# A change to a kernel

A Trainium2 kernel in raw Bass. Each change is traced through the code before it is run; then its result is given, and at the end why.

## The inputs

From the reference program:

~~~python
kernel_name = 'mk_adj_resnorm_d4_adj_r2_501ec7'
~~~

The reference program's inputs, by name, type and shape:

~~~text
x: float32 [128, 64, 384]
adj: float32 [128, 64, 64]
L0_gnn_Wl: float32 [2, 384, 384]
L0_gnn_bl: float32 [2, 384]
L0_gnn_Ws: float32 [2, 384, 384]
L0_gnn_bs: float32 [2, 384]
L0_gnn_Wr: float32 [2, 384, 384]
L0_gnn_br: float32 [2, 384]
L0_gnn_ln_w: float32 [2, 384]
L0_gnn_ln_b: float32 [2, 384]
L1_gnn_Wq: float32 [384, 384]
L1_gnn_Wk: float32 [384, 384]
L1_gnn_Wv: float32 [384, 384]
L1_gnn_bv: float32 [384]
L1_gnn_Wo: float32 [384, 384]
L1_gnn_bo: float32 [384]
L2_gnn_Wq: float32 [384, 384]
L2_gnn_bq: float32 [384]
L2_gnn_Wk: float32 [384, 384]
L2_gnn_bk: float32 [384]
L2_gnn_Wv: float32 [384, 384]
L2_gnn_bv: float32 [384]
L2_gnn_beta: float32 []
L3_gnn_W_left: float32 [2, 384, 384]
L3_gnn_W_right: float32 [2, 384, 384]
L3_gnn_W_lin: float32 [2, 384, 384]
L3_gnn_b_lin: float32 [2, 384]
L3_gnn_ln_a: float32 [2, 384]
L3_gnn_ln_b: float32 [2, 384]
~~~

## The kernel

This version passes the check below. Parts that the changes do not touch are left out, as marked.

~~~python
import concourse.bass as bass
from concourse import mybir
from contextlib import ExitStack
import numpy as np
def four_graph_layers(nc, x, adj, adj_t, weights, vectors, beta, out):
    fp32 = mybir.dt.float32
    fp32r = mybir.dt.float32r
    ALU = mybir.AluOpType
    ACT = mybir.ActivationFunctionType
    AX = mybir.AxisListType
    GRAPHS, N, D = x.shape
    P = 2 * N
    PAIRS = GRAPHS // 2
    C = D // P
    HEADS, HD = 12, 32
    HPC = P // HD
# ... lines 17 to 20 left out
    SCALE = {2: float(D) ** -0.5, 3: float(HD) ** -0.5}
    DIGCN, ATTN, REL = (0, 1), (2, 3), (4, 5)
    ALL = DIGCN + ATTN + REL
    MATS = [(0, 3), (3, 3), (6, 4), (10, 3), (13, 3), (16, 3)]
    VECS = [(0, 5), (5, 5), (10, 2), (12, 3), (15, 3), (18, 3)]
# ... lines 26 to 30 left out
    with ctx:
        def sb(name, shape, dt=fp32):
            return ctx.enter_context(nc.sbuf_tensor(name, shape, dt))
# ... lines 34 to 38 left out
        TARGET = [h0, x1, x2, x3, h3, out_t]
# ... lines 40 to 42 left out
        vec = sb("vec", [P, 2, 5, D])
        beta_col = sb("beta_col", [P, 1])
        beta_scaled = sb("beta_scaled", [P, 1])
        ident = sb("ident", [P, P])
# ... lines 47 to 54 left out
        xt_hi = sb("xt_hi", [P, 2, C, P], fp32r)
# ... lines 56 to 64 left out
        delta = sb("delta", [P, 2, P])
        dsum = sb("dsum", [P, 2, 1])
        denom = sb("denom", [P, 2, 1])
        rinv = sb("rinv", [P, 2, 1])
        delta3 = sb("delta3", [P, 2, 3, P])
        stats = sb("stats", [P, 2, 6])
# ... lines 71 to 77 stand in the diff
        zmv = sb("zmv", [P, 2, 2])
        zln = sb("zln", [P, 2, 3])
        fin = sb("fin", [P, 2, D])
# ... lines 81 to 83 left out
        addend = sb("addend", [P, 2, N])
        add_a = sb("add_a", [P, 2, N])
        add_b = sb("add_b", [P, 2, N])
        scores = sb("scores", [P, HEADS, N])
        shifted = sb("shifted", [P, HEADS, N])
        top = sb("top", [P, 2, HEADS])
        biggest = sb("biggest", [P, 2, HEADS])
        nonzero = sb("nonzero", [P, 2, HEADS])
        probs = sb("probs", [P, HEADS, P])
# ... lines 93 to 104 left out
        masked_u = sb("masked_u", [P, 2, 2, P])
# ... lines 106 to 111 stand in the diff
                self.sem = ctx.enter_context(nc.semaphore(name))
                self.passes = passes
            def upto(self, p, t):
                return self.sem, t + (self.passes.index(p) * PAIRS + 1)
# ... lines 116 to 119 left out
            def upto(self, p, t, b):
                done = self.passes.index(p) * (PAIRS // 2)
                return self.sems[b], (t - b) * (8 * self.n) + 16 * self.n * (done + 1)
# ... lines 123 to 127 left out
        stored = Loads("stored", ALL)
# ... lines 129 to 136 left out
        pool_waits = ctx.enter_context(nc.semaphore("pool_waits"))
        dve_waits = ctx.enter_context(nc.semaphore("dve_waits"))
        sp_waits = ctx.enter_context(nc.semaphore("sp_waits"))
        xt_ready = Count("xt_ready", ALL)
        xt_hi_ready = Count("xt_hi_ready", ALL)
        xt_lo_ready = Count("xt_lo_ready", ALL)
        GRAPH = DIGCN + REL
        u_ready = Count("u_ready", GRAPH)
        logits_ready = Count("logits_ready", GRAPH)
        masked_u_ready = Count("masked_u_ready", REL)
# ... lines 147 to 152 left out
        delta_t_ready = Count("delta_t_ready", GRAPH)
        delta_parts_ready = Count("delta_parts_ready", GRAPH)
        value_ready = [Count(f"value_ready{m}", GRAPH if m == 0 else DIGCN) for m in range(3)]
        value_kept = [Count(f"value_kept{m}", GRAPH if m == 0 else DIGCN) for m in range(3)]
        ctx_ready = Count("ctx_ready", GRAPH)
        ctx_stats = Count("ctx_stats", GRAPH)
        ctx_mean = Count("ctx_mean", GRAPH)
# ... lines 160 to 168 stand in the diff
        m_kept = [Count(f"m_kept{m}", REL) for m in range(2)]
        mt_ready = Count("mt_ready", REL)
        m_hi_ready = Count("m_hi_ready", REL)
        m_lo_ready = Count("m_lo_ready", REL)
# ... lines 173 to 183 left out
        v_kept = Count("v_kept", ATTN)
        addend_parts = Count("addend_parts", (3,))
# ... lines 186 to 198 stand in the diff
        hinv_ready = Count("hinv_ready", ATTN)
# ... lines 200 to 206 left out
        NORMED = (1, 2, 3, 5)
        z_ready = Count("z_ready", NORMED)
# ... lines 209 to 213 left out
        fin_ready = Count("fin_ready", ALL)
        def past(t, n):
            return not isinstance(t, int) or t >= n
# ... lines 217 to 232 left out
        def _(sp):
# ... lines 234 to 246 left out
            for p in ALL:
                if p:
                    end_pass(sp, p - 1, 0)
                def body(s, b, live, p=p):
# ... lines 251 to 276 left out
                    if live(2) and p in NORMED:
                        t = s - 2
                        if past(t, 2):
                            if p == 2:
                                sp.wait_ge(*res_biased.upto(p, t - 2)).then_inc(sp_waits, 1)
# ... lines 282 to 287 stand in the diff
        def _(pe):
            def three(outp, l_hi, l_lo, r_hi, r_lo):
# ... lines 290 to 303 left out
            def token_major(outp, p, m, b, src_hi=xt_hi, src_lo=xt_lo):
                w = p % 2
                return three(outp, lambda c: src_hi[:, b, c], lambda c: src_lo[:, b, c],
                             lambda c: w_hi[:, w, m, c], lambda c: w_lo[:, w, m, c])
# ... lines 308 to 331 left out
            def value(p, t, b, m):
                if past(t, 1):
                    pe.wait_ge(*value_kept[m].upto(p, t - 1))
                token_major(bank[:, m, 0:D], p, m, b).then_inc(value_ready[m].sem, 1)
            def transpose_delta(p, t, b):
# ... lines 337 to 351 stand in the diff
                                            start=(m == 0), stop=(m == parts - 1))
                last.then_inc(ctx_ready.sem, 1)
            def attention(p):
# ... lines 355 to 365 left out
                def transpose_qk(t):
                    for bk, slot, kept, ready in ((Q_BANK, 0, q_kept, qt_ready), (K_BANK, 1, k_kept, kt_ready)):
                        pe.wait_ge(*kept.upto(p, t))
                        for c in range(C):
                            last = nc.tensor.transpose(bank[:, bk, c * P:(c + 1) * P],
# ... lines 371 to 378 stand in the diff
                        last.then_inc(probs_t_ready[c].sem, 1)
                def mix(t, b):
# ... lines 381 to 393 left out
                def score(t):
                    pe.wait_ge(*q_lo_ready.upto(p, t))
                    pe.wait_ge(*kb_lo_ready.upto(p, t))
                    for c in range(C):
                        if past(t, 1):
                            pe.wait_ge(*probs_t_kept[c].upto(p, t - 1))
# ... lines 400 to 406 stand in the diff
                        pe.wait_ge(*heads_ready.upto(p, t + 1))
                    token_major(bank[:, V_BANK, 0:D], p, 3, b, ht_hi, ht_lo).then_inc(proj_ready.sem, 1)
                def transpose_heads(t):
# ... lines 410 to 415 left out
                    last.then_inc(ht_ready.sem, 1)
                def body(s, b, live):
# ... lines 418 to 431 stand in the diff
                        project(s - 3, o)
# ... lines 433 to 435 left out
            def relational(p):
                def body(s, b, live):
                    o = 1 - b
# ... lines 439 to 453 stand in the diff
                    if live(1):
# ... lines 455 to 461 stand in the diff
                        transpose_delta(p, s - 2, b)
                    if live(1):
# ... lines 464 to 473 stand in the diff
# ... lines 474 to 482 left out
        def _(act):
            def take_hi(p, t, b):
                act.wait_ge(*xt_ready.upto(p, t))
                if past(t, 2):
                    if p in DIGCN:
                        act.wait_ge(*value_ready[2].upto(p, t - 2))
                    elif p in ATTN:
# ... lines 490 to 499 stand in the diff
            def take_weights(p, k):
# ... lines 501 to 509 stand in the diff
                if p in NORMED:
                    act.wait_ge(*zln_shift.upto(p, t))
                    act.wait_ge(*z_mean.upto(p, t))
                    nc.scalar.activation(fin[:, b], z[:, b], ACT.Identity, bias=zln[:, b, 2:3],
                                         scale=zln[:, b, 1:2]).then_inc(fin_ready.sem, 1)
                else:
                    act.wait_ge(*offset.upto(p, t))
                    nc.scalar.activation(fin[:, b], y_b[:, b], ACT.Relu).then_inc(fin_ready.sem, 1)
            def exponentials(p, t, b):
# ... lines 519 to 521 left out
                if p in DIGCN:
                    if past(t, 2):
                        act.wait_ge(*denom_ready.upto(p, t - 2))
                    nc.scalar.activation(expo[:, b], logits[:, b], ACT.Exp, bias=low[:, b], scale=-1.0,
                                         accum_out=expsum[:, b]).then_inc(exp_ready.sem, 1)
# ... lines 527 to 552 stand in the diff
                def keep_qk(t):
                    for slot, (ready, kept, bk) in enumerate(((q_ready, q_kept, Q_BANK), (k_ready, k_kept, K_BANK))):
                        act.wait_ge(*ready.upto(p, t))
                        if past(t, 1):
# ... lines 557 to 573 stand in the diff
                    act.wait_ge(*kt_ready.upto(p, t))
                    for r in range(HPC):
                        rows = slice(r * HD, (r + 1) * HD)
                        last = nc.scalar.activation(kb_hi[rows, :, r],
                                                    bank[rows, K_BANK, 0:D].rearrange("p (c j) -> p c j", c=C),
                                                    ACT.Copy)
                        if r % 2:
                            last.then_inc(kb_hi_ready[r // 2].sem, 1)
                def keep_probs_t(t, b, c):
                    act.wait_ge(*probs_t_ready[c].upto(p, t))
                    if past(t, 2):
                        act.wait_ge(*mixed_ready.upto(p, t - 2))
                    nc.scalar.activation(
                        probs_t[:, b, c * HPC:(c + 1) * HPC].rearrange("p h i -> p (h i)"),
                        bank[:, c, :], ACT.Copy).then_inc(probs_t_kept[c].sem, 1)
                def take_heads(t, b):
                    act.wait_ge(*ht_ready.upto(p, t))
                    if past(t, 2):
                        act.wait_ge(*proj_ready.upto(p, t - 2))
                    nc.scalar.activation(ht_hi[:, b].rearrange("p c i -> p (c i)"), xt_ps, ACT.Copy
# ... lines 594 to 625 stand in the diff
                            act.wait_ge(*m_ready[m].upto(p, t))
                            if past(t, 1):
# ... lines 628 to 635 stand in the diff
                        take_hi(p, s, b)
                    if live(2):
                        t = s - 2
# ... lines 639 to 645 stand in the diff
                        act.wait_ge(*mt_ready.upto(p, t))
# ... lines 647 to 656 stand in the diff
                take_weights(0, k)
            for p in ALL:
                if p:
                    end_pass(act, p - 1, 0)
                (digcn if p in DIGCN else attention if p in ATTN else relational)(p)
# ... lines 662 to 668 stand in the diff
# ... lines 669 to 676 left out
            def mask_and_sum(p, t, b):
                dve.wait_ge(*exp_ready.upto(p, t))
# ... lines 679 to 685 stand in the diff
                dve.wait_ge(*delta_ready.upto(p, t))
                if p in DIGCN:
# ... lines 688 to 694 left out
                nc.vector.reciprocal(rinv[:, b], denom[:, b]).then_inc(rinv_ready.sem, 1)
            def ctx_moments(p, t, b):
                dve.wait_ge(*ctx_ready.upto(p, t))
# ... lines 698 to 705 stand in the diff
                dve.wait_ge(*z_stats.upto(p, t))
                if past(t, 2):
                    dve.wait_ge(*zln_shift.upto(p, t - 2)).then_inc(dve_waits, 1)
                nc.vector.bn_aggr(zmv[:, b], zstats[:, b]).then_inc(z_mean.sem, 1)
            def residual(p, t, b):
                dve.wait_ge(*offset.upto(p, t))
                dve.wait_ge(*res_loaded.upto(p, t, b))
                if past(t, 2):
                    dve.wait_ge(*fin_ready.upto(p, t - 2))
                nc.vector.scalar_tensor_tensor(out=z[:, b], in0=y_b[:, b], scalar=0.0, in1=res[:, b],
                                               op0=ALU.max, op1=ALU.add).then_inc(z_ready.sem, 1)
                z_moments(p, t, b)
            def keep_value(p, t, b, m, bk, bias):
                dve.wait_ge(*value_ready[m].upto(p, t))
                if past(t, 2):
                    dve.wait_ge(*ctx_ready.upto(p, t - 2))
                nc.vector.tensor_tensor(values[:, b, m * D:(m + 1) * D], bank[:, bk, 0:D],
                                        vec[:, p % 2, bias], ALU.add).then_inc(value_kept[m].sem, 1)
            def digcn(p):
                def body(s, b, live):
                    o = 1 - b
                    if live(1):
                        t = s - 1
                        dve.wait_ge(*u_ready.upto(p, t))
                        if past(t, 2):
                            dve.wait_ge(*exp_ready.upto(p, t - 2)).then_inc(dve_waits, 1)
                        nc.vector.tensor_tensor_reduce(
                            out=logits[:, o], in0=bank[:, Q_BANK, 0:P], in1=other_graph[:, :],
# ... lines 734 to 747 stand in the diff
                        dve.wait_ge(*delta_t_ready.upto(p, t))
                        if past(t, 2):
                            dve.wait_ge(*ctx_ready.upto(p, t - 2))
# ... lines 751 to 755 left out
            def attention(p):
                def keep_qk(t):
                    for slot, (ready, kept, bk) in enumerate(((q_ready, q_kept, Q_BANK), (k_ready, k_kept, K_BANK))):
                        dve.wait_ge(*ready.upto(p, t))
                        if past(t, 1):
                            dve.wait_ge(*kt_ready.upto(p, t - 1))
                        nc.vector.tensor_tensor(plain[:, slot], bank[:, bk, 0:D], vec[:, p % 2, 1 + slot], ALU.add
                                                ).then_inc(kept.sem, 1)
                def keep_v(t, b):
# ... lines 765 to 767 left out
                    nc.vector.tensor_tensor(
                        v_aug[:, b, 0:HEADS * VS].rearrange("p (h d) -> p h d", h=HEADS)[:, :, 0:HD],
                        bank[:, V_BANK, 0:D].rearrange("p (h d) -> p h d", h=HEADS),
# ... lines 771 to 777 stand in the diff
# ... lines 778 to 781 left out
                def take_q(t):
                    dve.wait_ge(*q_hi_ready.upto(p, t))
                    nc.vector.tensor_tensor(q_lo.rearrange("p c i -> p (c i)"), bank[:, Q_BANK, 0:D],
                                            q_hi.rearrange("p c i -> p (c i)").bitcast(fp32), ALU.subtract
                                            ).then_inc(q_lo_ready.sem, 1)
                def keep_probs_t(t, b, c):
                    dve.wait_ge(*probs_t_ready[c].upto(p, t))
                    if past(t, 2):
                        dve.wait_ge(*mixed_ready.upto(p, t - 2))
                    nc.vector.tensor_copy(probs_t[:, b, c * HPC:(c + 1) * HPC].rearrange("p h i -> p (h i)"),
                                          bank[:, c, :]).then_inc(probs_t_kept[c].sem, 1)
                def take_k(t):
                    for r in range(HPC):
                        if r % 2 == 0:
                            dve.wait_ge(*kb_hi_ready[r // 2].upto(p, t))
                        rows = slice(r * HD, (r + 1) * HD)
                        last = nc.vector.tensor_tensor(kb_lo[rows, :, r],
                                                       bank[rows, K_BANK, 0:D].rearrange("p (c j) -> p c j", c=C),
                                                       kb_hi[rows, :, r].bitcast(fp32), ALU.subtract)
                    last.then_inc(kb_lo_ready.sem, 1)
                def divide(t, b):
# ... lines 803 to 815 left out
                    elif past(t, 1):
                        dve.wait_ge(*z_ready.upto(p, t - 1))
                    nc.vector.tensor_tensor(heads[:, :].rearrange("p (h d) -> p h d", h=HEADS),
                                            mixed[:, :, 0:HD],
# ... lines 820 to 837 stand in the diff
                        largest(s - 2, b)
                    if live(1):
# ... lines 840 to 849 stand in the diff
# ... lines 850 to 872 left out
            def relational(p):
                def body(s, b, live):
                    o = 1 - b
                    if live(2):
# ... lines 877 to 884 left out
                        dve.wait_ge(*masked_u_ready.upto(p, t))
                        if past(t, 2):
                            dve.wait_ge(*exp_ready.upto(p, t - 2))
# ... lines 888 to 908 stand in the diff
# ... lines 909 to 916 left out
        def _(pool):
# ... lines 918 to 960 left out
            def ctx_scale(p, t, b):
# ... lines 962 to 969 stand in the diff
                    pool.wait_ge(*ln_step[0].upto(p, t)).then_inc(pool_waits, 1)
                    nc.gpsimd.tensor_scalar(at[1], at[0], 1e-12, None, ALU.add).then_inc(ln_step[1].sem, 1)
# ... lines 972 to 975 left out
                else:
# ... lines 977 to 983 left out
                    nc.gpsimd.tensor_scalar(at[3], at[2], 1e-3, None, ALU.add).then_inc(ln_extra[0].sem, 1)
                    pool.wait_ge(*ln_extra[0].upto(p, t))
                    nc.gpsimd.tensor_tensor(at[4], at[3], minus_one[:, :], ALU.pow).then_inc(ln_extra[1].sem, 1)
# ... lines 987 to 1014 stand in the diff
# ... lines 1015 to 1017 left out
                    if live(1):
# ... lines 1019 to 1023 left out
                        nc.gpsimd.tensor_tensor(umask[:, o, 0], edges[:, o], triangle[:, 0], ALU.mult
                                                ).then_inc(umask_low_ready.sem, 1)
# ... lines 1026 to 1035 stand in the diff
                    o = 1 - b
                    if live(1):
# ... lines 1038 to 1044 stand in the diff
                        else:
                            nc.gpsimd.tensor_scalar(add_a[:, o], edges_c[:, o], 0.0, -1.0, ALU.is_gt, ALU.add
# ... lines 1047 to 1056 left out
                    if live(3) and p == 2:
                        t = s - 3
                        pool.wait_ge(*res_loaded.upto(p, t, o))
                        if past(t, 2):
                            pool.wait_ge(*z_ready.upto(p, t - 2))
                        nc.gpsimd.tensor_tensor(y[:, o], res[:, o], vec[:, p % 2, 1], ALU.add
# ... lines 1063 to 1068 stand in the diff
                        pool.wait_ge(*res_loaded.upto(p, t, b))
                        if past(t, 2):
# ... lines 1071 to 1084 stand in the diff
            for p in ALL:
# ... lines 1086 to 1089 left out
def kernel(**inputs):
# ... lines 1091 to 1093 left out
    D, P = 384, 128
# ... lines 1095 to 1127 left out
~~~

## The check

Each version is built for the chip and then run in the instruction-level simulator with its race detector on. The run must end, and the outputs must be finite and agree with the reference within bounds. A version can fail by a data race, a semaphore race, a deadlock, NaN or inf, wrong values, a read of memory that it has not written, or a refusal by the build. The simulator fills memory that was never written with NaN and refuses most reads of bytes that still belong to an earlier tile.

## Change 1, to the kernel above

~~~diff
--- before.py
+++ after.py
@@ -71,7 +71,6 @@
         mv = sb("mv", [P, 2, 2])
         ln = sb("ln", [P, 2, 8])
         y = sb("y", [P, 2, D])
-        y_g = sb("y_g", [P, 2, D])
         y_b = sb("y_b", [P, 2, D])
         z = sb("z", [P, 2, D])
         zstats = sb("zstats", [P, 2, 6])
@@ -106,6 +105,7 @@
         delta_t = sb("delta_t", [P, 2, P])
         bank = ctx.enter_context(nc.psum_tensor("bank", [P, 8, 512], fp32))
         MIX_BANK, Q_BANK, V_BANK, K_BANK, T_BANK = 3, 4, 5, 6, 7
+        MT_BANK = 2
         xt_ps = bank[:, T_BANK, 0:D]
         class Count:
             def __init__(self, name, passes):
@@ -160,9 +160,7 @@
         ln_step = [Count(f"ln_step{k}", GRAPH) for k in range(3)]
         ln_extra = [Count(f"ln_extra{k}", REL) for k in range(2)]
         ln_scale = Count("ln_scale", GRAPH)
-        ln_shift = Count("ln_shift", GRAPH)
-        normed = Count("normed", GRAPH)
-        gained = Count("gained", GRAPH)
+        centred = Count("centred", GRAPH)
         offset = Count("offset", GRAPH)
         xt_plain_ready = Count("xt_plain_ready", DIGCN)
         m_ready = [Count(f"m_ready{m}", REL) for m in range(2)]
@@ -186,13 +184,13 @@
         addend_mask = Count("addend_mask", (3,))
         addend_mask2 = Count("addend_mask2", (3,))
         addend_ready = Count("addend_ready", ATTN)
-        scores_ready = Count("scores_ready", ATTN)
-        scores_kept = Count("scores_kept", ATTN)
-        top_ready = Count("top_ready", ATTN)
+        scores_ready = [Count(f"scores_ready{c}", ATTN) for c in range(C)]
+        scores_kept = [Count(f"scores_kept{c}", ATTN) for c in range(C)]
+        top_ready = [Count(f"top_ready{c}", ATTN) for c in range(C)]
         biggest_ready = Count("biggest_ready", (2,))
         nonzero_ready = Count("nonzero_ready", (2,))
-        shifted_ready = Count("shifted_ready", ATTN)
-        probs_ready = Count("probs_ready", ATTN)
+        shifted_ready = [Count(f"shifted_ready{c}", ATTN) for c in range(C)]
+        probs_ready = [Count(f"probs_ready{c}", ATTN) for c in range(C)]
         probs_t_ready = [Count(f"probs_t_ready{c}", ATTN) for c in range(C)]
         probs_t_kept = [Count(f"probs_t_kept{c}", ATTN) for c in range(C)]
         mixed_ready = Count("mixed_ready", ATTN)
@@ -282,6 +280,9 @@
                             else:
                                 sp.wait_ge(*z_ready.upto(p, t - 2)).then_inc(sp_waits, 1)
                         sp.dma_start(res[:, b], RESIDUAL[p][t]).then_inc(res_loaded.sems[b], 16)
+                    if live(4):
+                        sp.wait_ge(*fin_ready.upto(p, s - 4)).then_inc(sp_waits, 1)
+                        sp.dma_start(TARGET[p][s - 4], fin[:, b]).then_inc(stored.sems[b], 16)
                 over_pairs(sp, body)
             end_pass(sp, ALL[-1], 0)
         @block.tensor
@@ -337,15 +338,18 @@
                 pe.wait_ge(*delta_ready.upto(p, t))
                 if past(t, 1):
                     pe.wait_ge(*delta_parts_ready.upto(p, t - 1))
-                nc.tensor.transpose(bank[:, K_BANK, 0:P], delta[:, b], ident[:, :]
-                                    ).then_inc(delta_t_ready.sem, 1)
+                if p in DIGCN:
+                    outp = bank[:, K_BANK, 0:P]
+                else:
+                    outp = bank[:, Q_BANK, 2 * P:3 * P]
+                nc.tensor.transpose(outp, delta[:, b], ident[:, :]).then_inc(delta_t_ready.sem, 1)
             def context(p, t, b):
                 pe.wait_ge(*delta_parts_ready.upto(p, t))
                 parts = 3 if p in DIGCN else 1
                 for m in range(parts):
                     pe.wait_ge(*value_kept[m].upto(p, t))
                 if past(t, 1):
-                    pe.wait_ge(*normed.upto(p, t - 1))
+                    pe.wait_ge(*centred.upto(p, t - 1))
                 for m in range(parts):
                     left = delta3[:, b, m] if p in DIGCN else delta_t[:, b]
                     last = nc.tensor.matmul(bank[:, V_BANK, 0:D], left, values[:, b, m * D:(m + 1) * D],
@@ -371,8 +375,8 @@
                                                        plain[:, slot, c * P:(c + 1) * P], ident[:, :])
                         last.then_inc(ready.sem, 1)
                 def transpose_probs(t):
-                    pe.wait_ge(*probs_ready.upto(p, t))
                     for c in range(C):
+                        pe.wait_ge(*probs_ready[c].upto(p, t))
                         for r in range(HPC):
                             last = nc.tensor.transpose(bank[:, c, r * P:(r + 1) * P], probs[:, c * HPC + r],
                                                        ident[:, :])
@@ -400,7 +404,7 @@
                         for k, (l, r) in enumerate(((q_hi, kb_hi), (q_hi, kb_lo), (q_lo, kb_hi))):
                             last = nc.tensor.matmul(bank[:, c, :], l[:, c], r[:, c].rearrange("p r j -> p (r j)"),
                                                     start=(k == 0), stop=(k == 2))
-                    last.then_inc(scores_ready.sem, 1)
+                        last.then_inc(scores_ready[c].sem, 1)
                 def project(t, b):
                     pe.wait_ge(*ht_lo_ready.upto(p, t))
                     if before_last(t):
@@ -418,14 +422,16 @@
                     o = 1 - b
                     if live(1):
                         qkv(s - 1, o)
+                    if live(2):
+                        transpose_probs(s - 2)
+                    if live(1):
                         transpose_qk(s - 1)
-                    if live(2):
-                        transpose_probs(s - 2)
-                        mix(s - 2, b)
                     if live(0):
                         if p == 2 and past(s, 3):
                             pe.wait_ge(*ht_lo_ready.upto(p, s - 3))
                         transpose_x(p, s, b)
+                    if live(2):
+                        mix(s - 2, b)
                     if live(1):
                         score(s - 1)
                     if live(3) and p == 2:
@@ -439,15 +445,15 @@
                     if live(1):
                         t = s - 1
                         pe.wait_ge(*xt_lo_ready.upto(p, t))
-                        if past(t, 1):
-                            pe.wait_ge(*m_lo_ready.upto(p, t - 1))
                         for m in range(2):
+                            if past(t, 1):
+                                pe.wait_ge(*m_kept[m].upto(p, t - 1))
                             token_major(bank[:, m, 0:D], p, m, o).then_inc(m_ready[m].sem, 1)
                     if live(2):
                         t = s - 2
                         pe.wait_ge(*m_lo_ready.upto(p, t))
                         if past(t, 1):
-                            pe.wait_ge(*masked_u_ready.upto(p, t - 1))
+                            pe.wait_ge(*delta_parts_ready.upto(p, t - 1))
                         three(bank[:, Q_BANK, 0:2 * P],
                               lambda c: xt_hi[:, b, c], lambda c: xt_lo[:, b, c],
                               lambda c: m_hi[:, b, c], lambda c: m_lo[:, b, c]).then_inc(u_ready.sem, 1)
@@ -455,7 +461,7 @@
                         t = s - 1
                         if past(t, 1):
                             pe.wait_ge(*value_kept[0].upto(p, t - 1))
-                        token_major(bank[:, 2, 0:D], p, 2, o).then_inc(value_ready[0].sem, 1)
+                        token_major(bank[:, K_BANK, 0:D], p, 2, o).then_inc(value_ready[0].sem, 1)
                     if live(0):
                         transpose_x(p, s, b)
                     if live(2):
@@ -464,10 +470,12 @@
                         t = s - 1
                         for m in range(2):
                             pe.wait_ge(*m_kept[m].upto(p, t))
+                        if past(t, 1):
+                            pe.wait_ge(*m_lo_ready.upto(p, t - 1))
                         for c in range(C):
                             for m in range(2):
                                 at = (2 * c + m) * P
-                                last = nc.tensor.transpose(bank[:, at // 512, at % 512:at % 512 + P],
+                                last = nc.tensor.transpose(bank[:, MT_BANK + at // 512, at % 512:at % 512 + P],
                                                            plain[:, m, c * P:(c + 1) * P], ident[:, :])
                         last.then_inc(mt_ready.sem, 1)
                     if live(2):
@@ -490,10 +498,10 @@
                         act.wait_ge(*v_ready.upto(p, t - 2))
                     else:
                         act.wait_ge(*u_ready.upto(p, t - 2))
+                nc.scalar.activation(xt_hi[:, b].rearrange("p c i -> p (c i)"), xt_ps, ACT.Copy
+                                     ).then_inc(xt_hi_ready.sem, 1)
                 if p in DIGCN:
                     nc.scalar.activation(plain[:, b], xt_ps, ACT.Copy).then_inc(xt_plain_ready.sem, 1)
-                nc.scalar.activation(xt_hi[:, b].rearrange("p c i -> p (c i)"), xt_ps, ACT.Copy
-                                     ).then_inc(xt_hi_ready.sem, 1)
             def split_head(p, s):
                 if isinstance(s, int) and p + 1 < len(ALL) and 1 <= s <= MATS[p + 1][1]:
                     take_weights(p + 1, s - 1)
@@ -501,9 +509,6 @@
                 m = MATS[p][0] + k
                 act.wait_ge(weights_in[m % 2], 16 * (m // 2 + 1))
                 nc.scalar.activation(w_hi[:, p % 2, k], w_raw[:, m % 2], ACT.Copy).then_inc(weights_hi, 1)
-            def store(p, t, b):
-                act.wait_ge(*fin_ready.upto(p, t))
-                act.dma_start(TARGET[p][t], fin[:, b]).then_inc(stored.sems[b], 16)
             def finish(p, t, b):
                 if past(t, 2):
                     act.wait_ge(*stored.upto(p, t - 2, b))
@@ -527,26 +532,15 @@
                 else:
                     nc.scalar.activation(expo[:, b], logits[:, b], ACT.Exp, scale=1.0 / TEMPER
                                          ).then_inc(exp_ready.sem, 1)
-            def normalise(p, t, b):
-                act.wait_ge(*ln_shift.upto(p, t))
-                act.wait_ge(*ctx_ready.upto(p, t))
-                if past(t, 2):
-                    act.wait_ge(*gained.upto(p, t - 2))
-                nc.scalar.activation(y[:, b], bank[:, V_BANK, 0:D], ACT.Identity, bias=ln[:, b, 7:8],
-                                     scale=ln[:, b, 6:7]).then_inc(normed.sem, 1)
             def digcn(p):
                 def body(s, b, live):
                     o = 1 - b
+                    if live(1):
+                        exponentials(p, s - 1, o)
                     if live(4):
-                        store(p, s - 4, b)
-                    if live(1):
-                        exponentials(p, s - 1, o)
+                        finish(p, s - 4, b)
                     if live(0):
                         take_hi(p, s, b)
-                    if live(3):
-                        finish(p, s - 3, o)
-                    if live(2):
-                        normalise(p, s - 2, b)
                     split_head(p, s)
                 over_pairs(act, body)
             def attention(p):
@@ -557,17 +551,20 @@
                             act.wait_ge(*kt_ready.upto(p, t - 1))
                         nc.scalar.activation(plain[:, slot], bank[:, bk, 0:D], ACT.Copy).then_inc(kept.sem, 1)
                 def exponentials_of_heads(t):
-                    act.wait_ge(*shifted_ready.upto(p, t))
-                    if past(t, 1):
-                        act.wait_ge(*probs_t_ready[C - 1].upto(p, t - 1))
-                    for g in range(2):
-                        half = slice(g * N, g * N + N)
-                        last = nc.scalar.activation(probs[half, :, half], shifted[half], ACT.Exp, scale=SCALE[p])
-                    last.then_inc(probs_ready.sem, 1)
+                    for c in range(C):
+                        act.wait_ge(*shifted_ready[c].upto(p, t))
+                        if past(t, 1):
+                            act.wait_ge(*probs_t_ready[c].upto(p, t - 1))
+                        for g in range(2):
+                            half = slice(g * N, g * N + N)
+                            last = nc.scalar.activation(probs[half, c * HPC:(c + 1) * HPC, half],
+                                                        shifted[half, c * HPC:(c + 1) * HPC], ACT.Exp,
+                                                        scale=SCALE[p])
+                        last.then_inc(probs_ready[c].sem, 1)
                 def take_q(t):
                     act.wait_ge(*qt_ready.upto(p, t))
                     if past(t, 1):
-                        act.wait_ge(*scores_ready.upto(p, t - 1))
+                        act.wait_ge(*scores_ready[C - 1].upto(p, t - 1))
                     nc.scalar.activation(q_hi.rearrange("p c i -> p (c i)"), bank[:, Q_BANK, 0:D], ACT.Copy
                                          ).then_inc(q_hi_ready.sem, 1)
                 def take_k(t):
@@ -594,32 +591,27 @@
                                          ).then_inc(ht_hi_ready.sem, 1)
                 def body(s, b, live):
                     o = 1 - b
-                    if live(2):
-                        exponentials_of_heads(s - 2)
+                    if live(1) and p == 2:
+                        keep_qk(s - 1)
+                    if live(2):
+                        keep_probs_t(s - 2, b, 0)
+                        keep_probs_t(s - 2, b, 2)
+                    if live(1):
+                        take_q(s - 1)
+                        take_k(s - 1)
+                    if live(0):
+                        take_hi(p, s, b)
+                    if live(1):
+                        exponentials_of_heads(s - 1)
+                    if live(2) and p == 2:
+                        take_heads(s - 2, b)
                     if live(4):
                         finish(p, s - 4, b)
-                        store(p, s - 4, b)
-                    if live(1):
-                        if p == 2:
-                            keep_qk(s - 1)
-                        take_q(s - 1)
-                    if live(2):
-                        keep_probs_t(s - 2, b, 0)
-                    if live(1):
-                        take_k(s - 1)
-                    if live(2):
-                        keep_probs_t(s - 2, b, 2)
-                    if live(0):
-                        take_hi(p, s, b)
-                    if live(2) and p == 2:
-                        take_heads(s - 2, b)
                     split_head(p, s)
                 over_pairs(act, body)
             def relational(p):
                 def body(s, b, live):
                     o = 1 - b
-                    if live(4):
-                        store(p, s - 4, b)
                     if live(1):
                         t = s - 1
                         for m in range(2):
@@ -628,8 +620,6 @@
                                 act.wait_ge(*mt_ready.upto(p, t - 1))
                             nc.scalar.activation(plain[:, m], bank[:, m, 0:D], ACT.Copy
                                                  ).then_inc(m_kept[m].sem, 1)
-                    if live(3):
-                        normalise(p, s - 3, o)
                     if live(2):
                         exponentials(p, s - 2, b)
                     if live(0):
@@ -639,7 +629,7 @@
                         act.wait_ge(*delta_t_ready.upto(p, t))
                         if past(t, 2):
                             act.wait_ge(*ctx_ready.upto(p, t - 2))
-                        nc.scalar.activation(delta_t[:, b], bank[:, K_BANK, 0:P], ACT.Copy
+                        nc.scalar.activation(delta_t[:, b], bank[:, Q_BANK, 2 * P:3 * P], ACT.Copy
                                              ).then_inc(delta_parts_ready.sem, 1)
                     if live(1):
                         t = s - 1
@@ -647,10 +637,10 @@
                         if past(t, 2):
                             act.wait_ge(*u_ready.upto(p, t - 2))
                         nc.scalar.activation(m_hi[:, o].rearrange("p c i -> p (c i)"),
-                                             bank[:, 0:2, :].rearrange("p k i -> p (k i)")[:, 0:2 * D],
+                                             bank[:, MT_BANK:MT_BANK + 2, :].rearrange("p k i -> p (k i)")[:, 0:2 * D],
                                              ACT.Copy).then_inc(m_hi_ready.sem, 1)
-                    if live(3):
-                        finish(p, s - 3, o)
+                    if live(4):
+                        finish(p, s - 4, b)
                     split_head(p, s)
                 over_pairs(act, body)
             for k in range(MATS[0][1]):
@@ -662,7 +652,7 @@
         @block.vector
         def _(dve):
             def take_lo(p, t, b):
-                dve.wait_ge(*xt_hi_ready.upto(p, t))
+                dve.wait_ge(*(xt_plain_ready if p in DIGCN else xt_hi_ready).upto(p, t))
                 nc.vector.tensor_tensor(xt_lo[:, b].rearrange("p c i -> p (c i)"), xt_ps,
                                         xt_hi[:, b].rearrange("p c i -> p (c i)").bitcast(fp32),
                                         ALU.subtract).then_inc(xt_lo_ready.sem, 1)
@@ -679,7 +669,7 @@
                 dve.wait_ge(*edges_loaded.upto(p, t, b))
                 if past(t, 2):
                     dve.wait_ge(*delta_t_ready.upto(p, t - 2))
-                    dve.wait_ge(*ln_shift.upto(p, t - 2)).then_inc(dve_waits, 1)
+                    dve.wait_ge(*ln_scale.upto(p, t - 2)).then_inc(dve_waits, 1)
                 nc.vector.tensor_tensor_reduce(out=delta[:, b], in0=expo[:, b], in1=edges[:, b], scale=1.0,
                                                scalar=0.0, op0=ALU.mult, op1=ALU.add,
                                                accum_out=dsum[:, b]).then_inc(delta_ready.sem, 1)
@@ -698,8 +688,21 @@
                 nc.vector.bn_stats(stats[:, b], bank[:, V_BANK, 0:D]).then_inc(ctx_stats.sem, 1)
                 dve.wait_ge(*ctx_stats.upto(p, t))
                 if past(t, 2):
-                    dve.wait_ge(*ln_shift.upto(p, t - 2)).then_inc(dve_waits, 1)
+                    dve.wait_ge(*ln_scale.upto(p, t - 2)).then_inc(dve_waits, 1)
                 nc.vector.bn_aggr(mv[:, b], stats[:, b]).then_inc(ctx_mean.sem, 1)
+            def centre(p, t, b):
+                dve.wait_ge(*ctx_mean.upto(p, t))
+                nc.vector.scalar_tensor_tensor(out=y[:, b], in0=bank[:, V_BANK, 0:D], scalar=mv[:, b, 0:1],
+                                               in1=vec[:, p % 2, VECS[p][1] - 2], op0=ALU.subtract,
+                                               op1=ALU.mult).then_inc(centred.sem, 1)
+            def scale_and_offset(p, t, b):
+                dve.wait_ge(*centred.upto(p, t))
+                if p not in NORMED and past(t, 2):
+                    dve.wait_ge(*fin_ready.upto(p, t - 2))
+                dve.wait_ge(*ln_scale.upto(p, t)).then_inc(dve_waits, 1)
+                nc.vector.scalar_tensor_tensor(out=y_b[:, b], in0=y[:, b], scalar=ln[:, b, 6:7],
+                                               in1=vec[:, p % 2, VECS[p][1] - 1], op0=ALU.mult,
+                                               op1=ALU.add).then_inc(offset.sem, 1)
             def z_moments(p, t, b):
                 dve.wait_ge(*z_ready.upto(p, t))
                 nc.vector.bn_stats(zstats[:, b], z[:, b]).then_inc(z_stats.sem, 1)
@@ -734,14 +737,19 @@
                             scale=-1.0 / TEMPER, scalar=3.0e38, op0=ALU.add, op1=ALU.min,
                             accum_out=low[:, o]).then_inc(logits_ready.sem, 1)
                         mask_and_sum(p, t, o)
-                        keep_value(p, t, o, 0, 0, 0)
-                        keep_value(p, t, o, 1, 1, 1)
+                    if live(3):
+                        scale_and_offset(p, s - 3, o)
+                    if live(1):
+                        keep_value(p, s - 1, o, 0, 0, 0)
                     if live(3) and p in NORMED:
                         residual(p, s - 3, o)
+                    if live(1):
+                        keep_value(p, s - 1, o, 1, 1, 1)
                     if live(0):
                         take_lo(p, s, b)
                     if live(2):
                         ctx_moments(p, s - 2, b)
+                        centre(p, s - 2, b)
                     if live(1):
                         t = s - 1
                         keep_value(p, t, o, 2, 2, 2)
@@ -771,7 +779,7 @@
                         vec[:, p % 2, 0].rearrange("p (h d) -> p h d", h=HEADS), ALU.add
                     ).then_inc(v_kept.sem, 1)
                 def largest(t, b):
-                    dve.wait_ge(*scores_kept.upto(p, t))
+                    dve.wait_ge(*scores_kept[C - 1].upto(p, t))
                     nc.vector.tensor_reduce(biggest[:, b], scores[:, :, :], AX.X, ALU.max,
                                             apply_absolute_value=True).then_inc(biggest_ready.sem, 1)
                     dve.wait_ge(*biggest_ready.upto(p, t))
@@ -820,18 +828,22 @@
                                             factor[:, b].unsqueeze(2).broadcast_to([P, HEADS, HD]),
                                             ALU.mult).then_inc(heads_ready.sem, 1)
                 def keep_scores(t, b):
-                    dve.wait_ge(*scores_ready.upto(p, t))
                     dve.wait_ge(*addend_ready.upto(p, t))
-                    if past(t, 1):
-                        dve.wait_ge(*shifted_ready.upto(p, t - 1))
-                    for g in range(2):
-                        half = slice(g * N, g * N + N)
-                        last = nc.vector.tensor_tensor(
-                            scores[half], bank[half, 0:C, :].rearrange("p c (r j) -> p (c r) j", j=P)[:, :, half],
-                            addend[half, b].unsqueeze(1).broadcast_to([N, HEADS, N]), ALU.add)
-                    last.then_inc(scores_kept.sem, 1)
-                    dve.wait_ge(*scores_kept.upto(p, t))
-                    nc.vector.tensor_reduce(top[:, b], scores[:, :, :], AX.X, ALU.max).then_inc(top_ready.sem, 1)
+                    for c in range(C):
+                        heads_of_c = slice(c * HPC, (c + 1) * HPC)
+                        dve.wait_ge(*scores_ready[c].upto(p, t))
+                        if past(t, 1):
+                            dve.wait_ge(*shifted_ready[c].upto(p, t - 1))
+                        for g in range(2):
+                            half = slice(g * N, g * N + N)
+                            last = nc.vector.tensor_tensor(
+                                scores[half, heads_of_c],
+                                bank[half, c, :].rearrange("p (r j) -> p r j", j=P)[:, :, half],
+                                addend[half, b].unsqueeze(1).broadcast_to([N, HPC, N]), ALU.add)
+                        last.then_inc(scores_kept[c].sem, 1)
+                        dve.wait_ge(*scores_kept[c].upto(p, t))
+                        nc.vector.tensor_reduce(top[:, b, heads_of_c], scores[:, heads_of_c], AX.X, ALU.max
+                                                ).then_inc(top_ready[c].sem, 1)
                 def body(s, b, live):
                     o = 1 - b
                     if live(2) and p == 2:
@@ -840,10 +852,10 @@
                         if p == 3:
                             keep_qk(s - 1)
                         keep_v(s - 1, o)
+                    if live(2):
+                        keep_probs_t(s - 2, b, 1)
+                    if live(1):
                         take_q(s - 1)
-                    if live(2):
-                        keep_probs_t(s - 2, b, 1)
-                    if live(1):
                         take_k(s - 1)
                     if live(3) and p == 3:
                         z_moments(p, s - 3, o)
@@ -888,21 +900,24 @@
                         nc.vector.tensor_tensor(logits[:, b], masked_u[:, b, 0], masked_u[:, b, 1], ALU.add
                                                 ).then_inc(logits_ready.sem, 1)
                         mask_and_sum(p, t, b)
-                    if live(1):
-                        keep_value(p, s - 1, o, 0, 2, 0)
+                    if live(3):
+                        scale_and_offset(p, s - 3, o)
+                    if live(1):
+                        keep_value(p, s - 1, o, 0, K_BANK, 0)
                     if live(0):
                         take_lo(p, s, b)
+                    if live(3) and p in NORMED:
+                        residual(p, s - 3, o)
                     if live(1):
                         t = s - 1
                         dve.wait_ge(*m_hi_ready.upto(p, t))
                         nc.vector.tensor_tensor(m_lo[:, o].rearrange("p c i -> p (c i)"),
-                                                bank[:, 0:2, :].rearrange("p k i -> p (k i)")[:, 0:2 * D],
+                                                bank[:, MT_BANK:MT_BANK + 2, :].rearrange("p k i -> p (k i)")[:, 0:2 * D],
                                                 m_hi[:, o].rearrange("p c i -> p (c i)").bitcast(fp32),
                                                 ALU.subtract).then_inc(m_lo_ready.sem, 1)
-                    if live(3) and p in NORMED:
-                        residual(p, s - 3, o)
                     if live(2):
                         ctx_moments(p, s - 2, b)
+                        centre(p, s - 2, b)
                     split_tail(p, s)
                 over_pairs(dve, body)
             for k in range(MATS[0][1]):
@@ -962,8 +977,8 @@
                 pool.wait_ge(*ctx_mean.upto(p, t))
                 pool.wait_ge(*rinv_ready.upto(p, t))
                 if past(t, 2):
-                    pool.wait_ge(*normed.upto(p, t - 2)).then_inc(pool_waits, 1)
-                mean, var, r = mv[:, b, 0:1], mv[:, b, 1:2], rinv[:, b]
+                    pool.wait_ge(*offset.upto(p, t - 2)).then_inc(pool_waits, 1)
+                var, r = mv[:, b, 1:2], rinv[:, b]
                 at = [ln[:, b, k:k + 1] for k in range(8)]
                 if p in DIGCN:
                     nc.gpsimd.tensor_scalar(at[0], var, r, r, ALU.mult, ALU.mult).then_inc(ln_step[0].sem, 1)
@@ -987,28 +1002,12 @@
                     pool.wait_ge(*ln_extra[1].upto(p, t)).then_inc(pool_waits, 1)
                     inv = at[4]
                 nc.gpsimd.tensor_scalar(at[6], inv, r, None, ALU.mult).then_inc(ln_scale.sem, 1)
-                pool.wait_ge(*ln_scale.upto(p, t)).then_inc(pool_waits, 1)
-                nc.gpsimd.tensor_scalar(at[7], mean, at[6], -1.0, ALU.mult, ALU.mult).then_inc(ln_shift.sem, 1)
-            def gain_and_offset(p, t, b):
-                g_row, b_row = VECS[p][1] - 2, VECS[p][1] - 1
-                pool.wait_ge(*normed.upto(p, t))
-                nc.gpsimd.tensor_tensor(y_g[:, b], y[:, b], vec[:, p % 2, g_row], ALU.mult
-                                        ).then_inc(gained.sem, 1)
-                pool.wait_ge(*gained.upto(p, t))
-                if past(t, 2):
-                    if p in NORMED:
-                        pool.wait_ge(*z_ready.upto(p, t - 2))
-                    else:
-                        pool.wait_ge(*fin_ready.upto(p, t - 2))
-                nc.gpsimd.tensor_tensor(y_b[:, b], y_g[:, b], vec[:, p % 2, b_row], ALU.add
-                                        ).then_inc(offset.sem, 1)
             def digcn(p):
                 def body(s, b, live):
                     if live(3) and p in NORMED:
                         z_scale(p, s - 3, 1 - b)
                     if live(2):
                         ctx_scale(p, s - 2, b)
-                        gain_and_offset(p, s - 2, b)
                 over_pairs(pool, body)
             def relational(p):
                 def body(s, b, live):
@@ -1026,10 +1025,8 @@
                         pool.wait_ge(*umask_low_ready.upto(p, t))
                         nc.gpsimd.tensor_tensor(umask[:, o, 1], edges_t[:, o], triangle[:, 1], ALU.mult
                                                 ).then_inc(umask_ready.sem, 1)
-                    if live(3):
-                        gain_and_offset(p, s - 3, o)
-                        if p in NORMED:
-                            z_scale(p, s - 3, o)
+                    if live(3) and p in NORMED:
+                        z_scale(p, s - 3, o)
                 over_pairs(pool, body)
             def attention(p):
                 def body(s, b, live):
@@ -1038,7 +1035,7 @@
                         t = s - 1
                         pool.wait_ge(*edges_c_loaded.upto(p, t, o))
                         if past(t, 2):
-                            pool.wait_ge(*scores_kept.upto(p, t - 2)).then_inc(pool_waits, 1)
+                            pool.wait_ge(*scores_kept[C - 1].upto(p, t - 2)).then_inc(pool_waits, 1)
                         if p == 2:
                             nc.gpsimd.tensor_scalar(addend[:, o], edges_c[:, o], 2.0 / SCALE[2], None, ALU.mult
                                                     ).then_inc(addend_ready.sem, 1)
@@ -1063,6 +1060,17 @@
                                                 ).then_inc(res_biased.sem, 1)
                     if live(3) and p == 3:
                         z_scale(p, s - 3, o)
+                    if live(1):
+                        t = s - 1
+                        for c in range(C):
+                            heads_of_c = slice(c * HPC, (c + 1) * HPC)
+                            pool.wait_ge(*top_ready[c].upto(p, t))
+                            if past(t, 1):
+                                pool.wait_ge(*probs_ready[c].upto(p, t - 1))
+                            nc.gpsimd.tensor_tensor(
+                                shifted[:, heads_of_c], scores[:, heads_of_c],
+                                top[:, o, heads_of_c].unsqueeze(2).broadcast_to([P, HPC, N]),
+                                ALU.subtract).then_inc(shifted_ready[c].sem, 1)
                     if live(2) and p == 3:
                         t = s - 2
                         pool.wait_ge(*heads_ready.upto(p, t))
@@ -1071,14 +1079,6 @@
                             pool.wait_ge(*fin_ready.upto(p, t - 2))
                         nc.gpsimd.tensor_tensor(z[:, b], heads[:, :], res[:, b], ALU.add
                                                 ).then_inc(z_ready.sem, 1)
-                    if live(1):
-                        t = s - 1
-                        pool.wait_ge(*top_ready.upto(p, t))
-                        if past(t, 1):
-                            pool.wait_ge(*probs_ready.upto(p, t - 1))
-                        nc.gpsimd.tensor_tensor(shifted[:, :, :], scores[:, :, :],
-                                                top[:, o].unsqueeze(2).broadcast_to([P, HEADS, N]),
-                                                ALU.subtract).then_inc(shifted_ready.sem, 1)
                     if live(3) and p == 2:
                         z_scale(p, s - 3, o)
                 over_pairs(pool, body)
~~~

### Trace

1. Hunks in order.
   - `y_g` removed. `MT_BANK = 2` added.
   - `ln_shift`, `normed`, `gained` replaced by `centred`.
   - `scores_ready`, `scores_kept`, `top_ready`, `shifted_ready`, `probs_ready` become lists of C = 3.
   - The output store moves from ACT to SP.
   - PE: relational delta transpose goes to `bank[:, Q_BANK, 2P:3P]`; `context` waits on `centred`; probs and scores per c; attention order changed; relational value and MT move banks, M and MT change waits.
   - ACT: `xt_hi` before `plain`; `normalise` gone; `finish` at s-4; exponentials at s-1, per c.
   - DVE: `centre`, `scale_and_offset` added; `take_lo` waits on plain in DIGCN; per-c `keep_scores`.
   - Pool: shift and gain/offset removed; `ctx_scale` waits on `offset`; `shifted` per c, ahead of z for p = 3.

2. Arithmetic of the norm. Before: y = ctx·scale − mean·scale, then times gain, plus offset. After: `centre` gives (ctx − mean)·g, and `scale_and_offset` gives y·`ln[..6]` + b. The rows are `VECS[p][1] - 2` and `- 1`, 3 and 4 in DIGCN and 1 and 2 in REL, the same as the removed `g_row, b_row`. Equal up to rounding.

3. Operand legality. `centre` has one PSUM tensor input (`bank[:, V_BANK, 0:D]`), one SBUF tensor and a [P,1] SBUF scalar; the Trainium skill's PSUM page allows one PSUM tensor input to VectorE. `scale_and_offset` is all SBUF starting at partition 0. Both outputs are fp32.

4. Does `centre` read settled bytes? `mv` is written by `bn_aggr`, which increments `ctx_mean`, and `centre` opens with that wait. In the DIGCN and REL passes `y` is read only behind `centred.upto(p, t)`, and `ln` column 6 behind `ln_scale.upto(p, t)`. These explicit waits matter, since the Trainium skill's VectorE page says the drain alone does not make a same-engine read-after-write safe.

5. Removed waits on small buffers.
   - `mv[b]` rewritten at t: Pool's read at t-2 is behind `ln_scale.upto(p, t - 2)`. The mean is no longer read by Pool, and DVE's own read by `centre(t-2)` is covered by the wait on `centred` that opens `scale_and_offset(t-2)`, one trip before the rewrite.
   - `rinv[b]`: Pool's last read is `at[6] = inv * r`, which increments `ln_scale`; `mask_and_sum` waits for it.
   - `ln[b,6]`: `ctx_scale` now waits on `offset.upto(p, t - 2)`, the increment of its only reader.

6. `y_b` and `y` reuse. For p = 0 and 4, ACT reads `y_b`; `fin_ready.upto(p, t - 2)` guards the rewrite. For p = 1 and 5 the reader is `residual(t-2)` on DVE; `z_moments` waits on its `z_ready` before t. `y[b]` at t follows `scale_and_offset(t-2)`: trip t+1 against trip t+2, and `residual` or the next trips' waits lie between. That is closed by those waits.

7. V_BANK. PE's `context(t)` overwrites after `centred(t-1)`, and `centre` is DVE's last reader, after `bn_stats` whose `ctx_stats` is waited on. ACT no longer reads this bank.

8. Relational banks. MT takes 6·128 = 768 columns: bank 2 full and bank 3 columns 0–255. `[:, 0:2 * D]` is 768, so the read matches. M uses banks 0 and 1, u uses bank 4 columns 0–255, delta_t bank 4 columns 256–383, ctx bank 5, value bank 6, x bank 7. None is used twice, bank 4 apart.

9. Can bank 4 collide? The order is u(t), DVE masking, logits, exp, delta, then the transpose behind `delta_ready(t)`, so the masking read is finished. ACT copies behind `delta_t_ready(t)`. PE's next u waits on `delta_parts_ready(t-1)`, which also covers `masked_u_ready(t-1)`. The u group's first matmul clears the bank's bits, but delta_t is already consumed by then. Serialized.

10. Banks 0–3 and 6. M(t) overwrites bank m after `m_kept[m](t-1)`, its only reader. MT(t) waits on `m_lo_ready(t-1)`, and DVE's `m_lo` itself waits on `m_hi_ready`, so both readers are done and never overlap. `plain` is rewritten behind `mt_ready(t-1)`. Value in bank 6 waits on `value_kept[0](t-1)`.

11. T_BANK in DIGCN: ACT reads for `xt_hi`, then for `plain`. Does DVE meet the second read? `take_lo` waits on `xt_plain_ready`, the later of the two; it also covers `xt_hi`.

12. Attention per c. `scores_ready[c]` → `scores_kept[c]` → `top_ready[c]` → `shifted_ready[c]` → `probs_ready[c]` → PE transposes into bank c. So bank c is rewritten only after DVE has read it. Reverse: scores(t) c waits on `probs_t_kept[c](t-1)`; `scores` slices on `shifted_ready[c](t-1)`; `shifted` on `probs_ready[c](t-1)`; `probs` on `probs_t_ready[c](t-1)`. `q_hi` is read by every c, and `take_q` waits on `scores_ready[C - 1]`, the last. `addend` waits on `scores_kept[C - 1](t-2)`; DVE finishes c = 0, 1 earlier.
    Shapes: bank c is 512 = 4·128; `[:, :, half]` gives [64, 4, 64], equal to the broadcast addend.

13. Deadlock, first trips. At s = 1 ACT runs exponentials(0) needing Pool's shifted(0), DVE's top(0) and PE's score(0), all in trip 1; `transpose_probs` needs probs(0) only at s = 2. Steady trip s = 10, p = 3: ACT does exponentials(9), then finish(6). Pool's z(8) waits on `fin_ready(6)`, so `shifted(9)` must come before z; the diff moves it there. finish(6) needs z_scale(6), Pool's trip 9. Closed.

14. Trip 10, p = 2: `take_heads(8)` now follows exponentials(9). DVE's low part of heads must then come after `keep_scores(9)`; those lines are left out. `project` already follows `score` on PE. Nothing printed shows a cycle.

15. Stores. SP at trip s waits for `fin_ready(s-4)`, ACT's trip s. In the DIGCN and REL passes ACT's finish needs `offset(s-4)` from DVE trip s-1, and in every pass it needs `stored(s-6)` from SP trip s-2. Nothing in trip s shown needs a load from SP trip s+1. DVE at trip s waits on `fin_ready(s-5)`, ACT trip s-1. Last trips: ACT already used `live(4)`, so `over_pairs` reaches it. One store per slot is in flight, since `finish(t)` waits on `stored(t-2)`.

16. Relational and DIGCN loops: DVE at trip s takes `ln_scale(s-3)`, which depends on `ctx_mean(s-3)` from DVE trip s-1. PE `context(s-2)` takes `centred(s-3)` from trip s-1. No cycle. Semaphores grow by 10 − 2 = 8; the total cannot be formed. DVE's wait for the vector rows, and `end_pass`, are left out.

17. Weighing: no printed line fails. The riskiest access is delta_t sharing bank 4 with u, closed by `pe.wait_ge(*delta_parts_ready.upto(p, t - 1))`. The remaining doubt is the hidden DVE order in attention. The forecast is a pass.

Verdict before the run: it passes the check (chance of passing: 82 in 100).

### Result

The version passed the check.

## Why change 1 passed

A near version deadlocked:

~~~text
DeadlockException: Deadlock detected!
simulate(): machine quiescent with 41 timeline(s) still parked — deadlock:
  core 0 I-2990: parked on SemWait { wait: SyncWait { sync_type: semaphore, id: 194, ant_name: Some("probs_ready0"), wait_mode: sem_ge_imm, wait_value: Some(68), wait_reg: None }, receive_overhead_ns: 29 }
  core 0 I-3011: parked on De
~~~

From that version to this one:

~~~diff
--- before.py
+++ after.py
@@ -1061,12 +1061,4 @@
                     if live(3) and p == 3:
                         z_scale(p, s - 3, o)
-                    if live(2) and p == 3:
-                        t = s - 2
-                        pool.wait_ge(*heads_ready.upto(p, t))
-                        pool.wait_ge(*res_loaded.upto(p, t, b))
-                        if past(t, 2):
-                            pool.wait_ge(*fin_ready.upto(p, t - 2))
-                        nc.gpsimd.tensor_tensor(z[:, b], heads[:, :], res[:, b], ALU.add
-                                                ).then_inc(z_ready.sem, 1)
                     if live(1):
                         t = s - 1
@@ -1080,4 +1072,12 @@
                                 top[:, o, heads_of_c].unsqueeze(2).broadcast_to([P, HPC, N]),
                                 ALU.subtract).then_inc(shifted_ready[c].sem, 1)
+                    if live(2) and p == 3:
+                        t = s - 2
+                        pool.wait_ge(*heads_ready.upto(p, t))
+                        pool.wait_ge(*res_loaded.upto(p, t, b))
+                        if past(t, 2):
+                            pool.wait_ge(*fin_ready.upto(p, t - 2))
+                        nc.gpsimd.tensor_tensor(z[:, b], heads[:, :], res[:, b], ALU.add
+                                                ).then_inc(z_ready.sem, 1)
                     if live(3) and p == 2:
                         z_scale(p, s - 3, o)
~~~

The easiest place to break is the attention pass with `p == 3`. ACT now runs `exponentials_of_heads(s - 1)` before `finish(p, s - 4, b)`. Pool's z add, for t = s - 2, waits on `fin_ready.upto(p, t - 2)`, the `fin_ready` of s - 4.

The near version issued that add before `shifted`. At s = 4, Pool waits for `fin_ready` of t = 0. ACT reaches that finish only after the exponentials of t = 3, which need `shifted` of t = 3, queued behind the add on Pool. This is a cycle. Here `shifted_ready[c]` is incremented first, so ACT can go on to finish.

The message shows a wait for `probs_ready0` at 68. By `t + (self.passes.index(p) * PAIRS + 1)` that is t = 3 of pass 3, as PAIRS is 128 // 2 = 64. It is likely PE's `transpose_probs(3)`, a victim of the cycle.

The kernel before the change also had z before `shifted`. Its ACT ran `exponentials_of_heads(s - 2)`, fed by Pool one trip earlier, so that order was safe there.

The deciding rule comes from the code: each engine's issue order plus its waits must form no cycle. A chip run is not run.

The trace in hindsight. The forecast was right. Step 13 decided it: at s = 10 ACT runs exponentials of 9 and then finish of 6, while Pool's z of 8 waits on `fin_ready` of 6, so `shifted` of 9 must come first. The near version's deadlock confirms this. The counts recheck: 768 columns for MT, rows 3 and 4 or 1 and 2, and 10 - 2 = 8 more semaphores. Step 14 rested on left-out DVE lines, and step 16 left `end_pass`, the vector rows and the semaphore total open. The pass settles these for the simulator and the build only. Step 13's first trip also took the DVE place of `keep_scores` from lines not printed.

To carry over. When work on one engine is moved a trip earlier ahead of a step that another engine waits for, check that the other engine issues the moved work's input before that wait, at the first trip where the guarded wait is active.
